# A change to a kernel

A Trainium2 kernel in Tile for eight cores. Each change is traced through the code before it is run; then its result is given, and at the end why.

## The inputs

From the reference program:

~~~python
kernel_name = 'mk_decoder_preln_d1_seqx_r8_758483'
~~~

The reference program's inputs, by name, type and shape, before any split over the cores:

~~~text
x: bfloat16 [16, 56, 128]
ctx_768: bfloat16 [16, 1500, 96]
L0_attn_W_qkv: bfloat16 [128, 384]
L0_attn_b_qkv: bfloat16 [384]
L0_attn_W_out: bfloat16 [128, 128]
L0_attn_b_out: bfloat16 [128]
L0_xattn_Wq: bfloat16 [128, 1024]
L0_xattn_Wkv: bfloat16 [96, 2048]
L0_xattn_Wproj: bfloat16 [1024, 128]
L0_xattn_bproj: bfloat16 [128]
L0_ffn_gate_w: bfloat16 [8, 128]
L0_ffn_ln_gamma: bfloat16 [128]
L0_ffn_ln_beta: bfloat16 [128]
L0_ffn_fc1s: bfloat16 [8, 512, 128]
L0_ffn_b1s: bfloat16 [8, 512]
L0_ffn_fc2s: bfloat16 [8, 128, 512]
L0_ffn_b2s: bfloat16 [8, 128]
~~~

## The kernel

This version passes the check below. Lines that stand in the diff are not repeated here, as marked.

~~~python
# ... lines 1 to 14 stand in the diff
        "x": (m, None, None),
        "ctx_768": (m, None, None),
        "L0_xattn_Wq": (None, m),
# ... lines 18 to 45 stand in the diff
            return ps.tile([p, 2, 512], F32, name=name, tag="S", bufs=2)
        def psO(name):
# ... lines 48 to 114 stand in the diff
            ve = t([128, 1], F32, tag + "ve")
            rs = t([128, 1], F32, tag + "rs")
            V.bn_stats(st[:], src)
            V.bn_aggr(mv[:], st[:])
            V.tensor_scalar(ve[:], mv[:, 1:2], EPS, None, op0=ALU.add)
            G.tensor_tensor(rs[:], ve[:], mhalf[:], ALU.pow)
# ... lines 121 to 157 stand in the diff
        for half in range(2):
            s1 = psS(f"s1{half}")
            for g2 in range(2):
                g = half * 2 + g2
                for b in range(2):
                    T.matmul(s1[64 * b:64 * b + 64, g2, 0:224].rearrange("p (j q) -> p j q", j=4),
# ... lines 164 to 299 stand in the diff
        S.copy(x2T[:], pxt[:])
        st3 = t([128, 6], F32, "st3")
        mv3 = t([128, 2], F32, "mv3")
        V.bn_stats(st3[:], x2[:])
        V.bn_aggr(mv3[:], st3[:])
        ve3 = t([128, 2], F32, "ve3")
        V.tensor_scalar(ve3[:, 0:1], mv3[:, 1:2], EPS, None, op0=ALU.add)
        V.tensor_scalar(ve3[:, 1:2], mv3[:, 1:2], 1.0 + EPS, EPS * EPS, op0=ALU.mult, op1=ALU.add)
        rs3 = t([128, 2], F32, "rs3")
# ... lines 309 to 383 stand in the diff
~~~

## The check

Each version is built for the chip and then run in the instruction-level simulator with its race detector on. The run must end, and the outputs must be finite and agree with the reference within bounds. A version can fail by a data race, a semaphore race, a deadlock, NaN or inf, wrong values, a read of memory that it has not written, or a refusal by the build. The simulator fills memory that was never written with NaN and refuses most reads of bytes that still belong to an earlier tile. Tile gives a tile its slot at its first write; tiles of one tag take their slots in the order in which the code first writes them, while other ready work may be reordered; a deadlock over slots is found when the kernel is built.

## Change 1, to the kernel above

~~~diff
--- before.py
+++ after.py
@@ -1,14 +1,17 @@
 import numpy as np
+import ml_dtypes
 import concourse.bass as bass
 from concourse import mybir
 F32 = mybir.dt.float32
 BF = mybir.dt.bfloat16
+FH = mybir.dt.float16
 ALU = mybir.AluOpType
 ACTF = mybir.ActivationFunctionType
 AX = mybir.AxisListType
+ENG = mybir.EngineType
 EPS = 1e-5
 ALL = [list(range(8))]
-TIE = 1e-10
+TIE = 2.0 ** -37
 def input_shard_spec():
     m = ("core_a", "core_b", "hbm")
     return {
@@ -18,28 +21,42 @@
         "L0_xattn_Wproj": (m, None),
         "L0_ffn_fc1s": (m, None, None),
         "L0_ffn_fc2s": (m, None, None),
+        "L0_ffn_b1s": (m, None),
     }
 def _consts():
-    c = np.zeros((128, 12), np.float32)
     p = np.arange(128)
+    c = np.zeros((128, 24), np.float32)
     for j in range(4):
         c[:, j] = ((p // 8) % 4 == j)
+    c[:, 4] = p < 127
+    c[:, 5] = p == 127
     for e in range(8):
-        c[:, 4 + e] = (p % 8 == e) & (p < 24)
-    idx = np.zeros((8, 128), np.float32)
+        c[:, 8 + e] = ((p < 24) & (p % 8 == e)) | (p == 56) | (p == 57)
+        c[:, 16 + e] = -1.0 * ((p >= 32) & (p < 56) & ((p - 32) % 8 == e))
+    t = np.arange(896)
+    idx = np.stack([-(t // 128) * 128 * TIE, -(t % 128) * TIE]).astype(ml_dtypes.bfloat16)
+    own = np.zeros((8, 2, 128), np.float32)
     for r in range(8):
-        idx[r] = 112 * r + np.where(p < 64, np.minimum(p, 55), 56 + np.minimum(p - 64, 55))
-    return c, idx
+        i = 112 * r + np.where(p < 64, np.minimum(p, 55), 56 + np.minimum(p - 64, 55))
+        own[r, 0], own[r, 1] = (i // 128) * 128 * TIE, (i % 128) * TIE
+    own = np.repeat(own[:, :, None, :], 8, axis=2).astype(ml_dtypes.bfloat16)
+    eo = np.zeros((128, 2, 56), np.float16)
+    for b in range(2):
+        for s in range(56):
+            eo[64 * b + s, s % 2, 28 * b + s // 2] = 1
+    return c, idx, own, eo
 def kernel(tc, ins, outs):
     nc = tc.nc
     V, S, G, T, SY = nc.vector, nc.scalar, nc.gpsimd, nc.tensor, nc.sync
     out = outs[0]
     ins = {k: v[tuple(slice(None) for _ in v.shape)] for k, v in ins.items()}
-    cnp, inp = _consts()
+    cnp, inp, onp, enp = _consts()
     ctab = nc.inline_tensor(cnp, name="ctab")
     itab = nc.inline_tensor(inp, name="itab")
-    pid = G.partition_id()
-    with tc.sbuf_pool(name="sb", bufs=1) as sb, tc.psum_pool(name="ps", bufs=1) as ps:
+    otab = nc.inline_tensor(onp, name="otab")
+    etab = nc.inline_tensor(enp.reshape(128, 112), name="etab")
+    with tc.sbuf_pool(name="sb", bufs=1) as sb, tc.psum_pool(name="ps", bufs=1) as ps, \
+            tc.manual_schedule(engines={ENG.PE, ENG.DVE, ENG.Activation, ENG.SP}):
         def t(shape, dt, name, tag=None, bufs=None):
             return sb.tile(shape, dt, name=name, tag=tag or name, bufs=bufs or 1)
         def psS(name, dt=F32, p=128):
@@ -48,67 +65,56 @@
             return ps.tile([128, 2, 512], F32, name=name, tag="O", bufs=1)
         def psM(shape, dt, name):
             return ps.tile(shape, dt, name=name, tag="M", bufs=2)
+        def gather(dst, src):
+            with tc.collective(replica_groups=ALL, shared_outs=[dst], sems=1) as cc:
+                (rv,) = cc.sems
+                cc.remote_dma_broadcast_einops(dst, src, remote_sem=rv, repeat="R p f -> S p R f")
+                cc.wait_inc(rv, 16, acquire=[dst])
         xs = t([128, 128], BF, "xs")
         V.memset(xs[:], 0.0)
         SY.dma_start(xs[0:56, :], ins["x"][0])
-        SY.dma_start(xs[64:120, :], ins["x"][1])
+        S.dma_start(xs[64:120, :], ins["x"][1])
         wqkv = t([128, 384], BF, "wqkv")
         S.dma_start(wqkv[:], ins["L0_attn_W_qkv"][:, :])
-        rows = t([16, 128], BF, "rows")
-        V.memset(rows[:], 0.0)
-        SY.dma_start(rows[0:3, :], ins["L0_attn_b_qkv"].rearrange("(a b) -> a b", a=3))
-        SY.dma_start(rows[3:4, :], ins["L0_ffn_ln_gamma"].unsqueeze(0))
-        SY.dma_start(rows[4:5, :], ins["L0_ffn_ln_beta"].unsqueeze(0))
-        g8 = t([8, 128], BF, "g8")
-        SY.dma_start(g8[:], ins["L0_ffn_gate_w"][:, :])
-        cst = t([128, 12], F32, "cst")
-        S.dma_start(cst[:], ctab[:, :])
-        bout = t([128, 128], BF, "bout")
-        S.dma_start(bout[:], ins["L0_attn_b_out"].partition_broadcast(128))
-        wout = t([128, 128], BF, "wout")
-        S.dma_start(wout[:], ins["L0_attn_W_out"][:, :])
+        cst = t([128, 24], F32, "cst")
+        SY.dma_start(cst[:], ctab[:, :])
         wq2 = t([128, 128], BF, "wq2")
         SY.dma_start(wq2[:], ins["L0_xattn_Wq"][:, :])
-        wk2 = t([96, 128], BF, "wk2")
-        G.dma_start(wk2[:], ins["L0_xattn_Wkv"][:, bass.ds(pid * 128, 128)])
-        wv2 = t([96, 128], BF, "wv2")
-        G.dma_start(wv2[:], ins["L0_xattn_Wkv"][:, bass.ds(pid * 128 + 1024, 128)])
+        S.preload_act_table(ACTF.Exp)
+        ident = t([128, 128], BF, "ident")
+        V.memset(ident[:], 1.0)
+        G.affine_select(out=ident[:], in_=ident[:], pattern=[[-1, 128]], compare_op=ALU.is_equal, fill=0.0, base=0, channel_multiplier=1)
+        rowp = t([1, 640], BF, "rowp")
+        G.dma_start(rowp[:, 0:384], ins["L0_attn_b_qkv"].unsqueeze(0))
+        pid = G.partition_id()
+        identh = t([128, 128], FH, "identh")
+        mhalf = t([128, 1], F32, "mhalf")
+        V.memset(mhalf[:], -0.5)
+        ones1 = t([1, 128], BF, "ones1")
+        V.memset(ones1[:], 1.0)
+        tm1 = t([1, 128], BF, "tm1")
+        V.memset(tm1[:], 1.0)
+        V.memset(tm1[:].rearrange("p (b s) -> p b s", b=2)[:, :, 56:64], 0.0)
+        v9 = t([128, 16, 9], FH, "v9")
+        V.memset(v9[:, :, 8:9], 0.0)
+        V.memset(v9[0:56, :, 8:9], 1.0)
+        V.memset(v9[64:120, :, 8:9], 1.0)
+        V.tensor_copy(identh[:], ident[:])
+        wout = t([128, 128], BF, "wout")
+        y1 = [t([125, 12, 97], BF, f"y{b}") for b in range(2)]
+        ysrc = [ins["ctx_768"][b].rearrange("(p t) c -> p t c", t=12) for b in range(2)]
+        G.memset(y1[0][:, :, 96:97], 1.0)
+        SY.dma_start(wout[:], ins["L0_attn_W_out"][:, :])
+        SY.dma_start(y1[0][0:112, :, 0:96], ysrc[0][0:112])
+        SY.dma_start(y1[0][112:125, :, 0:96], ysrc[0][112:125])
         wp2 = t([128, 128], BF, "wp2")
         SY.dma_start(wp2[:], ins["L0_xattn_Wproj"][:, :])
-        y1 = []
-        for b in range(2):
-            y = t([125, 12, 97], BF, f"y{b}")
-            G.memset(y[:, :, 96:97], 1.0)
-            src = ins["ctx_768"][b].rearrange("(p t) c -> p t c", t=12)
-            SY.dma_start(y[0:112, :, 0:96], src[0:112])
-            SY.dma_start(y[112:125, :, 0:96], src[112:125])
-            y1.append(y)
-        own = t([128, 1], F32, "own")
-        G.dma_start(own[:], itab[bass.ds(pid, 1), :].rearrange("a p -> p a"))
-        bpj = t([128, 128], BF, "bpj")
-        S.dma_start(bpj[:], ins["L0_xattn_bproj"].partition_broadcast(128))
         f1 = t([128, 4, 128], BF, "f1")
         SY.dma_start(f1[:], ins["L0_ffn_fc1s"][0].rearrange("(c p) d -> p c d", p=128))
         f2 = t([128, 512], BF, "f2")
         SY.dma_start(f2[:], ins["L0_ffn_fc2s"][0])
-        b1r = t([128, 128], BF, "b1r")
-        G.memset(b1r[:], 0.0)
-        SY.dma_start(b1r[0:32, :], ins["L0_ffn_b1s"].rearrange("e (c f) -> (e c) f", f=128))
-        b2r = t([1, 1024], BF, "b2r")
-        SY.dma_start(b2r[:], ins["L0_ffn_b2s"].rearrange("e d -> (e d)").unsqueeze(0))
-        ident = t([128, 128], BF, "ident")
-        V.memset(ident[:], 1.0)
-        G.affine_select(out=ident[:], in_=ident[:], pattern=[[-1, 128]], compare_op=ALU.is_equal, fill=0.0, base=0, channel_multiplier=1)
-        identf = t([128, 128], F32, "identf")
-        G.tensor_copy(identf[:], ident[:])
-        mhalf = t([128, 1], F32, "mhalf")
-        V.memset(mhalf[:], -0.5)
-        ones1 = t([1, 128], BF, "ones1")
-        V.memset(ones1[:], 1.0)
-        v9 = t([128, 16, 9], BF, "v9")
-        V.memset(v9[:], 0.0)
-        V.memset(v9[0:56, :, 8:9], 1.0)
-        V.memset(v9[64:120, :, 8:9], 1.0)
+        wk2 = t([96, 128], BF, "wk2")
+        wv2 = t([96, 128], BF, "wv2")
         def rstd_of(src, tag):
             st = t([128, 6], F32, tag + "st")
             mv = t([128, 2], F32, tag + "mv")
@@ -121,37 +127,30 @@
             return mv, rs
         def norm(src, tag):
             mv, rs = rstd_of(src, tag)
-            xn = t([128, 128], BF, tag + "xn")
+            xn = t([128, 128], FH, tag + "xn")
             V.tensor_scalar(xn[:], src, mv[:, 0:1], rs[:], op0=ALU.subtract, op1=ALU.mult)
             return xn
         xn = norm(xs[:], "l1")
-        pt = psM([128, 128], BF, "pt1")
-        T.transpose(pt[:], xn[:], ident[:])
-        xnT = t([128, 128], BF, "xnT")
+        G.dma_start(wk2[:], ins["L0_xattn_Wkv"][:, bass.ds(pid * 128, 128)])
+        G.dma_start(wv2[:], ins["L0_xattn_Wkv"][:, bass.ds(pid * 128 + 1024, 128)])
+        G.dma_start(rowp[:, 384:512], ins["L0_attn_b_out"].unsqueeze(0))
+        pt = psM([128, 128], FH, "pt1")
+        T.transpose(pt[:], xn[:], identh[:])
+        xnT = t([128, 128], FH, "xnT")
         V.tensor_copy(xnT[:], pt[:])
-        pr = psM([128, 16], BF, "pr")
-        T.transpose(pr[:], rows[:], ident[0:16, 0:16])
-        cols = t([128, 16], F32, "cols")
-        S.copy(cols[:], pr[:])
-        gm = t([8, 1], F32, "gm")
-        V.reduce_sum(gm[:], g8[:], axis=AX.X)
-        V.tensor_scalar(gm[:], gm[:], 1.0 / 128.0, None, op0=ALU.mult)
-        gc = t([8, 128], F32, "gc")
-        V.tensor_scalar(gc[:], g8[:], gm[:], None, op0=ALU.subtract)
-        pgc = psM([128, 8], F32, "pgc")
-        T.transpose(pgc[:], gc[:], identf[0:8, 0:8])
-        gT = t([128, 8], F32, "gT")
-        S.copy(gT[:], pgc[:])
         pqk = psM([128, 2, 128], F32, "pqk")
-        T.matmul(pqk[:, 0, :], lhsT=wqkv[:, 0:128], rhs=xnT[:], start=True, stop=True)
-        T.matmul(pqk[:, 1, :], lhsT=wqkv[:, 128:256], rhs=xnT[:], start=True, stop=True)
+        for i in range(2):
+            T.matmul(pqk[:, i, :], lhsT=wqkv[:, 128 * i:128 * i + 128], rhs=xnT[:], start=True, stop=False)
+            T.matmul(pqk[:, i, :], lhsT=rowp[:, 128 * i:128 * i + 128], rhs=ones1[:], start=False, stop=True)
         pv = psM([128, 128], F32, "pv")
-        T.matmul(pv[:], lhsT=xnT[:], rhs=wqkv[:, 256:384], start=True, stop=True)
-        qm = t([128, 4, 128], BF, "qm")
-        V.scalar_tensor_tensor(out=qm[:], in0=pqk[:, 0, :].unsqueeze(1).to_broadcast([128, 4, 128]), scalar=cols[:, 0:1],
-                               in1=cst[:, 0:4].unsqueeze(2).to_broadcast([128, 4, 128]), op0=ALU.add, op1=ALU.mult)
-        kT = t([128, 128], BF, "kT")
-        S.activation(kT[:], pqk[:, 1, :], ACTF.Identity, bias=cols[:, 1:2])
+        T.matmul(pv[:], lhsT=xnT[:], rhs=wqkv[:, 256:384], start=True, stop=False)
+        T.matmul(pv[:], lhsT=tm1[:], rhs=rowp[:, 256:384], start=False, stop=True)
+        qm = t([128, 4, 128], FH, "qm")
+        kT = t([128, 128], FH, "kT")
+        for j in range(3):
+            V.tensor_scalar(qm[:, j, :], pqk[:, 0, :], cst[:, j:j + 1], None, op0=ALU.mult)
+        S.activation(qm[:, 3, :], pqk[:, 0, :], ACTF.Copy, scale=cst[:, 3:4])
+        S.copy(kT[:], pqk[:, 1, :])
         V.tensor_copy(v9[:, :, 0:8], pv[:].rearrange("p (h d) -> p h d", d=8))
         P1 = t([128, 904], BF, "P1")
         G.memset(P1[:, 896:904], 1.0)
@@ -164,136 +163,226 @@
                              lhsT=kT[32 * g:32 * g + 32, 64 * b:64 * b + 64],
                              rhs=qm[32 * g:32 * g + 32, :, 64 * b:64 * b + 56], start=True, stop=True)
             S.activation(P1[:, half * 448:half * 448 + 448].rearrange("p (g c) -> p g c", g=2), s1[:, :, 0:224], ACTF.Exp)
-        o1 = psM([128, 16, 9], F32, "o1")
-        for h in range(16):
-            for b in range(2):
-                T.matmul(o1[64 * b:64 * b + 64, h, :], lhsT=P1[64 * b:64 * b + 64, h * 56:h * 56 + 64],
-                         rhs=v9[64 * b:64 * b + 64, h, :], start=True, stop=True)
-        rc1 = t([128, 16], F32, "rc1")
-        V.reciprocal(rc1[:], o1[:, :, 8])
-        on1 = t([128, 16, 8], BF, "on1")
-        V.tensor_tensor(on1[:], o1[:, :, 0:8], rc1[:].unsqueeze(2).to_broadcast([128, 16, 8]), ALU.mult)
-        pa = psM([128, 128], BF, "pa")
-        T.transpose(pa[:], on1[:].rearrange("p h d -> p (h d)"), ident[:])
-        aT = t([128, 128], BF, "aT")
-        V.tensor_scalar(aT[:], pa[:], cols[:, 2:3], float(1.0 / np.sqrt(128.0)), op0=ALU.add, op1=ALU.mult)
-        po = psM([128, 128], F32, "po")
-        T.matmul(po[:], lhsT=aT[:], rhs=wout[:], start=True, stop=True)
-        xb = t([128, 128], F32, "xb")
-        G.tensor_tensor(xb[:], xs[:], bout[:], ALU.add)
-        x1 = t([128, 128], F32, "x1")
-        V.tensor_tensor(x1[:], po[:], xb[:], ALU.add)
-        x1b = t([128, 128], F32, "x1b")
-        G.tensor_tensor(x1b[:], x1[:], bpj[:], ALU.add)
-        pw = psM([128, 4, 128], BF, "pw")
+        pw = psM([128, 3, 128], BF, "pw")
         T.transpose(pw[:, 0, :], wq2[:], ident[:])
         T.transpose(pw[:, 1, 0:96], wk2[:], ident[0:96, 0:96])
         T.transpose(pw[:, 2, 0:96], wv2[:], ident[0:96, 0:96])
         wT = t([128, 3, 128], BF, "wT")
         V.tensor_copy(wT[:, 0, :], pw[:, 0, :])
         V.tensor_copy(wT[:, 1:3, 0:96], pw[:, 1:3, 0:96])
-        am = t([128, 448], BF, "am")
-        V.memset(am[:], 0.0)
+        pam = psM([128, 448], F32, "pam")
         for i in range(2):
-            pam = psM([128, 224], F32, f"pam{i}")
             r = slice(64 * i, 64 * i + 64)
-            T.matmul(pam[:, 0:96], lhsT=wT[r, 0, :], rhs=wT[r, 1, 0:96], start=True, stop=True)
-            T.matmul(pam[0:96, 96:224], lhsT=wT[r, 2, 0:96], rhs=wp2[r, :], start=True, stop=True)
-            V.tensor_copy(am[:, 96 * i:96 * i + 96], pam[:, 0:96])
-            V.tensor_copy(am[0:96, 192 + 128 * i:320 + 128 * i], pam[0:96, 96:224])
-        ama = t([128, 8, 448], BF, "ama")
-        with tc.collective(replica_groups=ALL, shared_outs=[ama[:]], sems=1) as cc:
-            (rv,) = cc.sems
-            cc.remote_dma_broadcast_einops(ama[:], am[:], remote_sem=rv, repeat="R p f -> S p R f")
-            cc.wait_inc(rv, 16, acquire=[ama[:]])
-        yT = []
+            T.matmul(pam[:, 96 * i:96 * i + 96], lhsT=wT[r, 0, :], rhs=wT[r, 1, 0:96], start=True, stop=True)
+        aw = t([128, 192], FH, "aw")
+        V.tensor_copy(aw[:], pam[:, 0:192])
+        o1 = psM([128, 16, 9], F32, "o1")
+        for h in range(16):
+            for b in range(2):
+                T.matmul(o1[64 * b:64 * b + 64, h, :], lhsT=P1[64 * b:64 * b + 64, h * 56:h * 56 + 64],
+                         rhs=v9[64 * b:64 * b + 64, h, :], start=True, stop=True)
+        awa = t([128, 8, 192], FH, "awa")
+        gather(awa[:], aw[:])
+        rc1 = t([128, 16], F32, "rc1")
+        V.reciprocal(rc1[:], o1[:, :, 8])
+        V.tensor_scalar(rc1[:], rc1[:], float(1.0 / np.sqrt(128.0)), None, op0=ALU.mult)
+        on1 = t([128, 16, 8], FH, "on1")
+        V.tensor_tensor(on1[:], o1[:, :, 0:8], rc1[:].unsqueeze(2).to_broadcast([128, 16, 8]), ALU.mult)
+        pa = psM([128, 128], FH, "pa")
+        T.transpose(pa[:], on1[:].rearrange("p h d -> p (h d)"), identh[:])
+        aT = t([128, 128], FH, "aT")
+        V.tensor_copy(aT[:], pa[:])
+        po = psM([128, 128], F32, "po")
+        T.matmul(po[:], lhsT=ones1[:], rhs=rowp[:, 384:512], start=True, stop=False)
+        T.matmul(po[:], lhsT=aT[:], rhs=wout[:], start=False, stop=True)
+        x1 = t([128, 128], F32, "x1")
+        V.tensor_tensor(x1[:], po[:], xs[:], ALU.add)
+        yT = [t([96, 12, 128], BF, f"yT{b}") for b in range(2)]
+        def ytrans(b, lo, hi):
+            py = psM([96, 8, 128], BF, f"py{b}{lo}")
+            for k in range(lo, hi):
+                T.transpose(py[:, k - lo, 0:125], y1[b][:, k, 0:96], ident[0:125, 0:125])
+            return py
+        def ycopy(eng, b, lo, hi, py):
+            (eng.copy if eng is S else eng.tensor_copy)(yT[b][:, lo:hi, 0:125], py[:, 0:hi - lo, 0:125])
+        xn2 = norm(x1[:], "l2")
+        py0 = ytrans(0, 0, 4)
+        ycopy(S, 0, 0, 4, py0)
+        pt2 = psM([128, 128], FH, "pt2")
+        T.transpose(pt2[:], xn2[:], identh[:])
+        xn2T = t([128, 128], FH, "xn2T")
+        V.tensor_copy(xn2T[:], pt2[:])
+        qT = t([96, 2, 896], FH, "qT")
+        pq = [psS("pq0"), psO("pq1")]
         for b in range(2):
-            yt = t([96, 12, 128], BF, f"yT{b}")
-            for lo, hi in ((0, 8), (8, 12)):
-                py = psM([96, 8, 128], BF, f"py{b}{lo}")
-                for k in range(lo, hi):
-                    T.transpose(py[:, k - lo, 0:125], y1[b][:, k, 0:96], ident[0:125, 0:125])
-                V.tensor_copy(yt[:, lo:hi, 0:125], py[:, 0:hi - lo, 0:125])
-            yT.append(yt)
-        fT = t([128, 1024], BF, "fT")
-        pf1 = psM([128, 512], BF, "pf1")
-        for c in range(4):
-            T.transpose(pf1[:, 128 * c:128 * c + 128], f1[:, c, :], ident[:])
-        V.tensor_copy(fT[:, 0:512], pf1[:])
-        pf2 = psM([128, 512], BF, "pf2")
-        for c in range(4):
-            T.transpose(pf2[:, 128 * c:128 * c + 128], f2[:, 128 * c:128 * c + 128], ident[:])
-        V.tensor_copy(fT[:, 512:1024], pf2[:])
-        fw = t([128, 8, 1024], BF, "fw")
-        with tc.collective(replica_groups=ALL, shared_outs=[fw[:]], sems=1) as cc:
-            (rv,) = cc.sems
-            cc.remote_dma_broadcast_einops(fw[:], fT[:], remote_sem=rv, repeat="R p f -> S p R f")
-            cc.wait_inc(rv, 16, acquire=[fw[:]])
-        xn2 = norm(x1[:], "l2")
-        pt2 = psM([128, 128], BF, "pt2")
-        T.transpose(pt2[:], xn2[:], ident[:])
-        xn2T = t([128, 128], BF, "xn2T")
-        V.tensor_copy(xn2T[:], pt2[:])
-        xv = xn2T[:].rearrange("p (b s) -> p b s", b=2)[:, :, 0:56]
-        qT = t([96, 2, 896], BF, "qT")
-        for half in range(2):
-            pq = psS(f"pq{half}")
-            for k in range(8):
-                h = half * 8 + k
-                T.matmul(pq[0:96, k // 4, (k % 4) * 112:(k % 4) * 112 + 112].rearrange("p (b s) -> p b s", b=2),
-                         lhsT=ama[:, h // 2, 96 * (h % 2):96 * (h % 2) + 96], rhs=xv, start=True, stop=True)
-            for b in range(2):
-                src = pq[0:96, :, 0:448].rearrange("p a (k b s) -> p a k b s", k=4, b=2)[:, :, :, b, :]
-                dst = qT[:, b, half * 448:half * 448 + 448].rearrange("p (a k s) -> p a k s", a=2, k=4)
-                if b == 0:
-                    V.tensor_copy(dst, src)
-                else:
-                    S.copy(dst, src)
+            for h in range(16):
+                T.matmul(pq[b][0:96, h // 8, (h % 8) * 56:(h % 8) * 56 + 56], lhsT=awa[:, h // 2, 96 * (h % 2):96 * (h % 2) + 96],
+                         rhs=xn2T[:, 64 * b:64 * b + 56], start=True, stop=True)
+            if b == 0:
+                V.tensor_copy(qT[:, 0, 0:448], pq[0][0:96, 0, 0:448])
+                S.copy(qT[:, 0, 448:896], pq[0][0:96, 1, 0:448])
+        V.tensor_copy(qT[:, 1, 0:448], pq[1][0:96, 0, 0:448])
+        V.tensor_copy(qT[:, 1, 448:896], pq[1][0:96, 1, 0:448])
+        G.memset(y1[1][:, :, 95:97], 1.0)
+        SY.dma_start(y1[1][0:112, :, 0:96], ysrc[1][0:112])
+        SY.dma_start(y1[1][112:125, :, 0:96], ysrc[1][112:125])
+        G.dma_start(rowp[:, 512:640], ins["L0_xattn_bproj"].unsqueeze(0))
+        rows2 = t([2, 128], BF, "rows2")
+        SY.dma_start(rows2[0:1, :], ins["L0_ffn_ln_gamma"].unsqueeze(0))
+        SY.dma_start(rows2[1:2, :], ins["L0_ffn_ln_beta"].unsqueeze(0))
+        b1r = t([1, 512], BF, "b1r")
+        SY.dma_start(b1r[:], ins["L0_ffn_b1s"])
+        g8 = t([8, 128], BF, "g8")
+        SY.dma_start(g8[:], ins["L0_ffn_gate_w"][:, :])
+        b2r = t([1, 1024], BF, "b2r")
+        SY.dma_start(b2r[:], ins["L0_ffn_b2s"].rearrange("e d -> (e d)").unsqueeze(0))
+        EO = t([128, 112], FH, "EO")
+        SY.dma_start(EO[:], etab[:, :])
+        spa = t([64, 8, 112], BF, "spa")
+        G.memset(spa[0:32], 0.0)
+        G.memset(spa[32:64], 1.0)
+        SY.dma_start(spa[56:58].rearrange("p r f -> p (r f)"), itab[:, :])
+        sel = t([64, 8, 128], BF, "sel")
+        G.tensor_copy(sel[:], cst[0:64, 8:16].unsqueeze(2).to_broadcast([64, 8, 128]))
+        G.dma_start(sel[58:60].rearrange("p a b -> p (a b)"), otab[bass.ds(pid, 1)].rearrange("r i e f -> (r i) (e f)"))
+        identf = t([128, 128], F32, "identf")
+        G.tensor_copy(identf[:], ident[:])
+        EF = t([128, 112], F32, "EF")
+        G.tensor_copy(EF[:], EO[:])
+        e127 = t([1, 128], BF, "e127")
+        G.memset(e127[:], 0.0)
+        G.memset(e127[:, 127:128], 1.0)
+        C1 = t([128, 128], FH, "C1")
+        G.affine_select(out=C1[:], in_=ident[:], pattern=[[0, 128]], compare_op=ALU.not_equal, fill=-1.0, base=-127, channel_multiplier=1)
+        LW = t([128, 128], FH, "LW")
+        gm = t([8, 1], F32, "gm")
+        gc = t([8, 128], F32, "gc")
+        gT = t([128, 8], F32, "gT")
+        cols = t([128, 2], F32, "cols")
+        mw = t([96, 256], FH, "mw")
+        mwa = t([96, 8, 256], FH, "mwa")
+        fT = t([128, 1024], FH, "fT")
+        fraw = t([128, 512], BF, "fraw")
+        fw = t([128, 8, 1024], FH, "fw")
+        hs = [t([128, 2, 8, 64], FH, f"hs{i}") for i in range(2)]
+        for i in range(2):
+            G.memset(hs[i][:, :, :, 56:64], 0.0)
+        def side(i):
+            if i == 0:
+                py = ytrans(0, 4, 12)
+                ycopy(V, 0, 4, 12, py)
+            elif i == 2:
+                pam2 = psM([128, 448], F32, "pam2")
+                for k in range(2):
+                    r = slice(64 * k, 64 * k + 64)
+                    T.matmul(pam2[0:96, 128 * k:128 * k + 128], lhsT=wT[r, 2, 0:96], rhs=wp2[r, :], start=True, stop=True)
+                V.tensor_copy(mw[:], pam2[0:96, 0:256])
+                gather(mwa[:], mw[:])
+            elif i == 3:
+                pr = psM([128, 2], BF, "pr")
+                T.transpose(pr[:], rows2[:], ident[0:2, 0:2])
+                V.tensor_copy(cols[:], pr[:])
+                V.tensor_scalar(LW[:], C1[:], cols[:, 0:1], None, op0=ALU.mult)
+                V.tensor_copy(LW[:, 127:128], cols[:, 1:2])
+                pf = psM([128, 512], BF, "pf1")
+                for c in range(4):
+                    T.transpose(pf[:, 128 * c:128 * c + 128], f1[:, c, :], ident[:])
+                V.tensor_copy(fraw[:], pf[:])
+            elif i == 4:
+                pf = psM([128, 512], BF, "pf2")
+                for c in range(4):
+                    T.transpose(pf[:, 128 * c:128 * c + 128], f2[:, 128 * c:128 * c + 128], ident[:])
+                V.tensor_copy(fT[:, 512:1024], pf[:])
+            elif i == 5:
+                pf = psM([128, 512], F32, "pf3")
+                T.matmul(pf[:], lhsT=LW[:], rhs=fraw[:], start=True, stop=False)
+                T.matmul(pf[:], lhsT=e127[:], rhs=b1r[:], start=False, stop=True)
+                V.tensor_copy(fT[:, 0:512], pf[:])
+                gather(fw[:], fT[:])
+            elif i == 7:
+                py = ytrans(1, 0, 8)
+                ycopy(V, 1, 0, 8, py)
+            elif i == 8:
+                py = ytrans(1, 8, 12)
+                ycopy(V, 1, 8, 12, py)
+            elif i == 9:
+                V.reduce_sum(gm[:], g8[:], axis=AX.X)
+                V.tensor_scalar(gm[:], gm[:], 1.0 / 128.0, None, op0=ALU.mult)
+                V.tensor_scalar(gc[:], g8[:], gm[:], None, op0=ALU.subtract)
+                pgc = psM([128, 8], F32, "pgc")
+                T.transpose(pgc[:], gc[:], identf[0:8, 0:8])
+                V.tensor_copy(gT[:], pgc[:])
         x2 = t([128, 128], F32, "x2")
-        for b in range(2):
-            oo = psO(f"oo{b}")
-            def pvmm(k, P):
-                for j in range(7):
-                    bank, col = (0, j) if j < 4 else (1, j - 4)
-                    T.matmul(oo[:, bank, col * 97:col * 97 + 97], lhsT=P[:, 128 * j:128 * j + 128], rhs=y1[b][:, k, :],
-                             start=(k == 0 and j in (0, 4)), stop=(k == 11), skip_group_check=True)
-            prev = None
-            for k in range(12):
-                s2 = psS(f"s2{b}_{k}")
-                for i in range(2):
-                    T.matmul(s2[0:125, i, 0:448], lhsT=yT[b][:, k, 0:125], rhs=qT[:, b, 448 * i:448 * i + 448], start=True, stop=True)
-                if prev is not None:
-                    pvmm(*prev)
-                P = t([125, 896], BF, f"P{b}_{k}", tag="P", bufs=3)
-                S.activation(P[:].rearrange("p (a c) -> p a c", a=2), s2[0:125, :, 0:448], ACTF.Exp, scale=0.125)
-                prev = (k, P)
-            pvmm(*prev)
-            rc = t([128, 7], F32, f"rc{b}")
-            on = t([128, 7, 96], BF, f"on{b}")
-            for bank, lo, n in ((0, 0, 4), (1, 4, 3)):
-                o3 = oo[:, bank, 0:97 * n].rearrange("p (j c) -> p j c", c=97)
-                V.reciprocal(rc[:, lo:lo + n], o3[:, :, 96])
-                V.tensor_tensor(on[:, lo:lo + n, :], o3[:, :, 0:96], rc[:, lo:lo + n].unsqueeze(2).to_broadcast([128, n, 96]), ALU.mult)
-            pot = psM([96, 896], BF, f"pot{b}")
+        on = [t([128, 7, 96], FH, f"on{b}") for b in range(2)]
+        oT = [t([96, 904], FH, f"oT{b}") for b in range(2)]
+        rc = [t([128, 7], F32, f"rc{b}") for b in range(2)]
+        oo = {}
+        Ps = {}
+        def smm(b, k):
+            s2 = psS(f"s2{b}_{k}")
+            for i in range(2):
+                T.matmul(s2[0:125, i, 0:448], lhsT=yT[b][:, k, 0:125], rhs=qT[:, b, 448 * i:448 * i + 448], start=True, stop=True)
+            P = t([125, 896], BF, f"P{b}_{k}", tag="P", bufs=5)
+            S.activation(P[:].rearrange("p (a c) -> p a c", a=2), s2[0:125, :, 0:448], ACTF.Exp, scale=0.125)
+            Ps[b, k] = P
+        def pvmm(b, k):
+            if k == 0:
+                oo[b] = psO(f"oo{b}")
+            P = Ps.pop((b, k))
             for j in range(7):
-                T.transpose(pot[:, 128 * j:128 * j + 128], on[:, j, :], ident[:])
-            oT = t([96, 904], BF, f"oT{b}")
-            V.memset(oT[:, 896:904], 0.0)
-            V.tensor_copy(oT[:, 0:896], pot[:])
+                bank, col = (0, j) if j < 4 else (1, j - 4)
+                T.matmul(oo[b][:, bank, col * 97:col * 97 + 97], lhsT=P[:, 128 * j:128 * j + 128], rhs=y1[b][:, k, :],
+                         start=(k == 0 and j in (0, 4)), stop=(k == 11), skip_group_check=True)
+        def normalize(b):
+            o3 = [oo[b][:, bank, 0:97 * n].rearrange("p (j c) -> p j c", c=97) for bank, n in ((0, 4), (1, 3))]
+            V.reciprocal(rc[b][:, 0:4], o3[0][:, :, 96])
+            V.reciprocal(rc[b][:, 4:7], o3[1][:, :, 96])
+            V.tensor_tensor(on[b][:, 0:4, :], o3[0][:, :, 0:96], rc[b][:, 0:4].unsqueeze(2).to_broadcast([128, 4, 96]), ALU.mult)
+            if b == 0:
+                V.tensor_tensor(on[b][:, 4:7, :], o3[1][:, :, 0:96], rc[b][:, 4:7].unsqueeze(2).to_broadcast([128, 3, 96]), ALU.mult)
+            else:
+                for j in range(3):
+                    S.activation(on[b][:, 4 + j, :], o3[1][:, j, 0:96], ACTF.Copy, scale=rc[b][:, 4 + j:5 + j])
+        def otrans(b):
+            pot = psM([96, 896], FH, f"pot{b}")
+            for j in range(7):
+                T.transpose(pot[:, 128 * j:128 * j + 128], on[b][:, j, :], identh[:])
+            if b == 0:
+                V.tensor_copy(oT[b][:, 0:896], pot[:])
+            else:
+                V.tensor_copy(oT[b][:, 0:512], pot[:, 0:512])
+                S.copy(oT[b][:, 512:896], pot[:, 512:896])
+        def project(b):
             px = psM([128, 128], F32, f"px{b}")
             rr = slice(64 * b, 64 * b + 64)
+            T.matmul(px[rr, :], lhsT=ones1[:, 0:64], rhs=rowp[:, 512:640], start=True, stop=False)
             for h in range(16):
-                T.matmul(px[rr, :], lhsT=oT[:, h * 56:h * 56 + 64], rhs=ama[0:96, h // 2, 192 + 128 * (h % 2):320 + 128 * (h % 2)],
-                         start=(h == 0), stop=(h == 15))
-            V.tensor_tensor(x2[rr, :], px[rr, :], x1b[rr, :], ALU.add)
-        tri = t([128, 896], F32, "tri")
-        it32 = t([128, 896], F32, "it32")
-        G.iota(it32[:], pattern=[[1, 896]], base=0, channel_multiplier=0, allow_small_or_imprecise_dtypes=True)
-        V.tensor_scalar(tri[:], it32[:], own[:], -TIE, op0=ALU.is_lt, op1=ALU.mult)
-        selb = t([24, 8], BF, "selb")
-        G.tensor_copy(selb[:], cst[0:24, 4:12])
-        selB = t([24, 8, 128], BF, "selB")
-        G.tensor_copy(selB[:], selb[:].unsqueeze(2).to_broadcast([24, 8, 128]))
+                T.matmul(px[rr, :], lhsT=oT[b][:, h * 56:h * 56 + 64], rhs=mwa[:, h // 2, 128 * (h % 2):128 * (h % 2) + 128],
+                         start=False, stop=(h == 15))
+            V.tensor_tensor(x2[rr, :], px[rr, :], x1[rr, :], ALU.add)
+        for b in range(2):
+            G.memset(oT[b][:, 896:904], 0.0)
+        pend = []
+        for i in range(24):
+            b, k = divmod(i, 12)
+            smm(b, k)
+            pend.append((b, k))
+            lag = 2 if i < 13 else 3
+            while len(pend) > lag:
+                pvmm(*pend.pop(0))
+                if (b, k) and pend and pend[0] == (1, 0):
+                    normalize(0)
+            side(i)
+            if i == 16:
+                otrans(0)
+            if i == 18:
+                project(0)
+        for bk in pend:
+            pvmm(*bk)
+        S.preload_act_table(ACTF.Gelu_apprx_tanh)
+        normalize(1)
+        otrans(1)
+        project(1)
         pxt = psM([128, 128], F32, "pxt")
         T.transpose(pxt[:], x2[:], identf[:])
         x2T = t([128, 128], F32, "x2T")
@@ -309,75 +398,98 @@
         G.tensor_tensor(rs3[:], ve3[:], mhalf[:].to_broadcast([128, 2]), ALU.pow)
         pg = psM([128, 8], F32, "pg")
         T.matmul(pg[:], lhsT=x2T[:], rhs=gT[:], start=True, stop=True)
-        vown = t([128, 8], F32, "vown")
-        S.activation(vown[:], pg[:], ACTF.Tanh, scale=rs3[:, 0:1])
-        V.tensor_scalar(vown[:], vown[:], 1.0, 0.5, op0=ALU.add, op1=ALU.mult)
-        sp = t([128, 24], BF, "sp")
-        r1 = t([128, 16], F32, "r1")
-        V.tensor_copy(sp[:, 0:8], vown[:])
-        V.tensor_tensor(r1[:, 0:8], vown[:], sp[:, 0:8], ALU.subtract)
-        V.tensor_copy(sp[:, 8:16], r1[:, 0:8])
-        V.tensor_tensor(r1[:, 8:16], r1[:, 0:8], sp[:, 8:16], ALU.subtract)
-        V.tensor_copy(sp[:, 16:24], r1[:, 8:16])
-        psp = psM([24, 128], BF, "psp")
-        T.transpose(psp[:], sp[:], ident[:])
-        spT = t([24, 112], BF, "spT")
-        V.tensor_copy(spT[:].rearrange("p (b s) -> p b s", b=2), psp[:].rearrange("p (b s) -> p b s", b=2)[:, :, 0:56])
-        spa = t([24, 8, 112], BF, "spa")
-        with tc.collective(replica_groups=ALL, shared_outs=[spa[:]], sems=1) as cc:
-            (rv,) = cc.sems
-            cc.remote_dma_broadcast_einops(spa[:], spT[:], remote_sem=rv, repeat="R p f -> S p R f")
-            cc.wait_inc(rv, 16, acquire=[spa[:]])
-        z = t([128, 128], BF, "z")
-        V.tensor_scalar(z[:], x2[:], mv3[:, 0:1], rs3[:, 1:2], op0=ALU.subtract, op1=ALU.mult)
-        u = t([128, 128], F32, "u")
-        V.tensor_scalar(u[:], x2[:], mv3[:, 0:1], rs3[:, 0:1], op0=ALU.subtract, op1=ALU.mult)
-        xu = t([128, 128], F32, "xu")
-        G.tensor_tensor(xu[:], x2[:], u[:], ALU.add)
-        pz = psM([128, 128], BF, "pz")
-        T.transpose(pz[:], z[:], ident[:])
-        zT = t([128, 128], BF, "zT")
-        V.tensor_scalar(zT[:], pz[:], cols[:, 3:4], cols[:, 4:5], op0=ALU.mult, op1=ALU.add)
         oe = psO("oe")
         for i in range(2):
             T.matmul(oe[:, i, :], lhsT=ones1[:], rhs=b2r[:, 512 * i:512 * i + 512], start=True, stop=False, skip_group_check=True)
-        def fc2(e, hh):
-            for c in range(4):
-                T.matmul(oe[:, e // 4, (e % 4) * 128:(e % 4) * 128 + 128], lhsT=hh[:, c, :], rhs=fw[:, e, 512 + 128 * c:640 + 128 * c],
-                         start=False, stop=(c == 3), skip_group_check=True)
-        prev = None
+        v3 = t([128, 3, 8], F32, "v3")
+        th = t([128, 8], F32, "th")
+        S.activation(th[:], pg[:], ACTF.Tanh, scale=rs3[:, 0:1])
+        z = t([128, 128], FH, "z")
+        V.tensor_scalar(z[:], x2[:], mv3[:, 0:1], rs3[:, 1:2], op0=ALU.subtract, op1=ALU.mult)
+        V.tensor_scalar(v3[:, 0, :], th[:], 1.0, 0.5, op0=ALU.add, op1=ALU.mult)
+        vb = v3[:].rearrange("p a e -> p (a e)").bitcast(BF).rearrange("p (n two) -> p n two", two=2)[:, :, 1]
+        V.tensor_tensor(v3[:, 1, :], v3[:, 0, :], vb[:, 0:8], ALU.subtract)
+        V.tensor_tensor(v3[:, 2, :], v3[:, 1, :], vb[:, 8:16], ALU.subtract)
+        pz = psM([128, 128], FH, "pz")
+        T.transpose(pz[:], z[:], identh[:])
+        zT = t([128, 128], FH, "zT")
+        S.activation(zT[:], pz[:], ACTF.Identity, scale=cst[:, 4:5], bias=cst[:, 5:6])
+        psp = psM([64, 128], BF, "psp")
+        T.transpose(psp[0:24, :], vb, ident[:])
+        T.transpose(psp[32:56, :], vb, ident[:])
+        spT = t([24, 112], BF, "spT")
+        V.tensor_copy(spT[:].rearrange("p (b s) -> p b s", b=2), psp[0:24, :].rearrange("p (b s) -> p b s", b=2)[:, :, 0:56])
+        gather(spa[0:24], spT[:])
+        V.tensor_tensor(sel[32:56], psp[32:56, :].unsqueeze(1).to_broadcast([24, 8, 128]),
+                        cst[32:56, 16:24].unsqueeze(2).to_broadcast([24, 8, 128]), ALU.mult)
+        u = t([128, 128], F32, "u")
+        xu = t([128, 128], F32, "xu")
+        V.tensor_scalar(u[:], x2[:], mv3[:, 0:1], rs3[:, 0:1], op0=ALU.subtract, op1=ALU.mult)
+        V.tensor_tensor(xu[:], x2[:], u[:], ALU.add)
+        Ev = t([128, 8, 112], FH, "Ev")
         for e in range(8):
-            ph = psM([128, 4, 128], F32, f"ph{e}")
-            T.matmul(ph[:], lhsT=b1r[:], rhs=ident[:, 4 * e:4 * e + 4].unsqueeze(2).to_broadcast([128, 4, 128]), start=True, stop=False, skip_group_check=True)
-            for c in range(4):
-                T.matmul(ph[:, c, :], lhsT=fw[:, e, 128 * c:128 * c + 128], rhs=zT[:], start=False, stop=True, skip_group_check=True)
-            if prev is not None:
-                fc2(*prev)
-            hh = t([128, 4, 128], BF, f"hh{e}", tag="hh", bufs=3)
-            S.activation(hh[:], ph[:], ACTF.Gelu_apprx_tanh)
-            prev = (e, hh)
-        fc2(*prev)
+            G.tensor_scalar(Ev[:, e, :], EO[:], v3[:, 0, e:e + 1], None, op0=ALU.mult)
+        oes = t([128, 8, 128], FH, "oes")
+        zv = zT[:].rearrange("p (b s) -> p b s", b=2)[:, :, 0:56]
+        def fc1(p):
+            ph = psS(f"ph{p}")
+            for e2 in range(2):
+                for c in range(4):
+                    T.matmul(ph[:, e2, 112 * c:112 * c + 112].rearrange("p (b s) -> p b s", b=2),
+                             lhsT=fw[:, 2 * p + e2, 128 * c:128 * c + 128], rhs=zv, start=True, stop=True)
+            S.activation(hs[p % 2][:, :, :, 0:56], ph[:, :, 0:448].rearrange("p a (c s) -> p a c s", s=56), ACTF.Gelu_apprx_tanh)
+        def fc2(p):
+            for e2 in range(2):
+                e = 2 * p + e2
+                hh = hs[p % 2][:, e2].rearrange("p (c b) s -> p c (b s)", b=2)
+                for c in range(4):
+                    T.matmul(oe[:, e // 4, (e % 4) * 128:(e % 4) * 128 + 128], lhsT=hh[:, c, :], rhs=fw[:, e, 512 + 128 * c:640 + 128 * c],
+                             start=False, stop=(c == 3), skip_group_check=True)
         rank = t([128, 8], F32, "rank")
+        dw = t([128, 8, 112], FH, "dw")
+        def dmm(e):
+            dd = psS(f"dd{e}")
+            for i in range(2):
+                T.matmul(dd[:, i, 0:448], lhsT=sel[:, e, :], rhs=spa[:, 4 * i:4 * i + 4, :], start=True, stop=True)
+            return dd
+        def rk(e, dd, act):
+            jk = t([128, 2, 448], BF, f"jk{e}", tag="jka" if act else "jkv", bufs=2)
+            if act:
+                S.activation(jk[:], dd[:, :, 0:448], ACTF.Sign, accum_out=rank[:, e:e + 1])
+            else:
+                V.tensor_scalar(jk[:], dd[:, :, 0:448], 0.0, None, op0=ALU.is_gt, op1=ALU.add, accum_out=rank[:, e:e + 1])
+        def weigh(e, act):
+            V.scalar_tensor_tensor(out=dw[:, e, :], in0=rank[:, e:e + 1].to_broadcast([128, 112]), scalar=-672.0 if act else 111.5,
+                                   in1=Ev[:, e, :], op0=ALU.is_lt, op1=ALU.mult)
+        fc1(0)
+        fc1(1)
+        fc2(0)
+        fc1(2)
+        fc2(1)
+        fc1(3)
+        fc2(2)
+        V.tensor_copy(oes[:, 0:4, :], oe[:, 0, :].rearrange("p (e d) -> p e d", e=4))
+        fc2(3)
+        S.copy(oes[:, 4:8, :], oe[:, 1, :].rearrange("p (e d) -> p e d", e=4))
+        res = psM([56, 2, 128], F32, "res")
+        for i in range(2):
+            T.matmul(res[:, i, :], lhsT=EF[:, 56 * i:56 * i + 56], rhs=xu[:], start=(i == 0), stop=False, skip_group_check=True)
+        def comb(e, stop):
+            for i in range(2):
+                T.matmul(res[:, i, :], lhsT=dw[:, e, 56 * i:56 * i + 56], rhs=oes[:, e, :], start=False, stop=stop, skip_group_check=True)
+        acts = (1, 3, 5)
         for e in range(8):
-            bb = psS(f"bb{e}")
-            for i in range(2):
-                T.matmul(bb[:, i, 0:448], lhsT=selB[:, e, :], rhs=spa[:, 4 * i:4 * i + 4, :], start=True, stop=True)
-            jk = t([128, 2, 448], BF, f"jk{e}", tag="jk", bufs=2)
-            V.scalar_tensor_tensor(out=jk[:], in0=bb[:, :, 0:448], scalar=vown[:, e:e + 1], in1=tri[:].rearrange("p (a c) -> p a c", a=2),
-                                   op0=ALU.subtract, op1=ALU.is_gt, accum_out=rank[:, e:e + 1])
-        w = t([128, 8], F32, "w")
-        V.scalar_tensor_tensor(out=w[:], in0=rank[:], scalar=111.5, in1=vown[:], op0=ALU.is_lt, op1=ALU.mult)
-        acc = xu
-        for e in range(8):
-            last = e == 7
-            na = t([128, 128], BF if last else F32, f"acc{e}", tag="res" if last else "acc", bufs=1 if last else 2)
-            V.scalar_tensor_tensor(out=na[:], in0=oe[:, e // 4, (e % 4) * 128:(e % 4) * 128 + 128], scalar=w[:, e:e + 1], in1=acc[:], op0=ALU.mult, op1=ALU.add)
-            acc = na
-        every = t([128, 8, 128], BF, "every")
-        with tc.collective(replica_groups=ALL, shared_outs=[every[:]], sems=1) as cc:
-            (rv,) = cc.sems
-            cc.remote_dma_broadcast_einops(every[:], acc[:], remote_sem=rv, repeat="R p f -> S p R f")
-            cc.wait_inc(rv, 16, acquire=[every[:]])
-        ov = out.rearrange("(r b) s e -> b s r e", r=8)
-        SY.dma_start(ov[0], every[0:56, :, :])
-        S.dma_start(ov[1], every[64:120, :, :])
+            dd = dmm(e)
+            rk(e, dd, e in acts)
+            if e >= 2:
+                comb(e - 2, False)
+            weigh(e, e in acts)
+        comb(6, False)
+        comb(7, True)
+        ro = t([56, 256], BF, "ro")
+        V.tensor_copy(ro[:, 0:128], res[:, 0, :])
+        S.copy(ro[:, 128:256], res[:, 1, :])
+        every = t([56, 8, 256], BF, "every")
+        gather(every[:], ro[:])
+        ov = out.rearrange("(r b) s e -> r (b s e)", r=8).rearrange("r (p f) -> p r f", f=256)
+        SY.dma_start(ov, every[:])
~~~

### Trace

1. Hunks in order.
 - Header and `_consts`: fp16 added, `TIE` = 2^-37, `cst` [128,24], tables `itab`, `otab`, `etab`.
 - Context: `tc.manual_schedule` for PE, DVE, Activation, SP.
 - Loads: `rowp`, `tm1`, `identh`, `v9`, `y1`; helper `gather`.
 - First attention: biases move into PSUM, `qm`/`kT` become fp16.
 - Weight products: `pam0`/`pam1` become one `pam`, later `pam2`; `am` splits into `aw` and `mw`.
 - Second attention: `side(i)`, `pend`, P bufs 5, `pq1` on tag O.
 - FFN: LayerNorm folded into `fT`, `hs` ping-pong.
 - Routing: `v3`, `spa`/`sel` difference matmul, `Sign` ranks, `res` and `ro`, new output layout.

2. PSUM space. S is 2 x 2 banks, O is 1 x 2, M is 2 x 1: eight. The M tiles `py` (8·128·2 = 2048 B), `pam` (1792 B) and `pot` (896·2 = 1792 B) each fit one bank.

3. Does the value path keep its pad rows? `xs` rows 56:64 are zero, so `xn` is zero there. `tm1` is zeroed at 56:64 of each half, so `pv` is zero there. The ones column of `v9` is set only on 0:56 and 64:120. Columns 0:8 come from `V.tensor_copy(v9[:, :, 0:8], ...)`. The value bias passes through because the weights sum to one; `rc1` carries 1/sqrt(128). Values hold.

4. `G.memset(y1[1][:, :, 95:97], 1.0)` also writes column 95. The two SP DMAs after it in the code write 0:96 on partitions 0:112 and 112:125. Tile tracks the overlapping write, so column 95 ends as data and 96 as ones.

5. Could PE order deadlock on O? `pq1` is read by two V copies before the loop. At i=2 the list exceeds lag 2, and (0,0) pops and takes `oo[0]`. At i=12 the list is [(0,11),(1,0)]. At i=13 the lag is 3 and nothing pops. At i=14 (0,11) pops, `pend[0] == (1, 0)`, and `normalize(0)` is emitted. At i=15 (1,0) pops and takes the O slot after its readers in code order. `oe` follows `normalize(1)`. No cycle.

6. P slots: at i=23 before popping, the outstanding tiles are 20 to 23, four of five. On tag M, each tile's readers are emitted before the second tile after it; for example `res` follows `pz` and `psp`, both already read. `project(0)` at i=18 reads `mwa`, gathered at i=2. These close.

7. LayerNorm folding. `C1` is identity with row 127 all -1, and `LW` multiplies by gamma with column 127 replaced by beta. Row m<127 of `fT` is gamma_m W_m - gamma_127 W_127; row 127 is beta·W plus b1 through `e127`. `zT` is z on rows below 127 and 1 on row 127 through `cst[:, 4:6]`. Since z sums to zero, this equals the old form. `b1r` is [1,512] from the new shard.

8. Rank matmul rows of `sel`/`spa`: 0:24 parts of v_j; 24:32 zero; 32:56 ones against minus own parts; 56:58 index terms with `sel` 1; 58:60 own index with `spa` 1; 60:64 `sel` 0. All 64 rows are written. The truncated bf16 halves split 24 bits exactly into 8+8+8. For `Sign`, the sum is 2r-895: r=111 gives -673, r=112 gives -671, so -672 separates them; 111.5 serves the count form. Correct.

9. Output: `eo` sends token (b,s) to row 28b+s//2, half s%2, so `ro` row m holds tokens 2m and 2m+1. 56·256 = 14336 = 2·56·128. `start=(i == 0)` clears the bank of `res` once and the second half overwrites where bits are clear. `hs` tails are zeroed; `fc1(2)` reuses `hs[0]` after `fc2(0)`. These hold.

10. Do two engines meet in one bank? `qm` on V and S reads `pqk`; `pot1` is read by V and S. Two different engines within one tensor are serialised by Tile, as the Tile rules say. This does not cover two PE writes, so those need their own look.

11. PE writes by row tile. The unchanged code has `T.matmul(s1[64 * b:64 * b + 64, g2, 0:224]...` with `kT[32 * g:32 * g + 32, ...]`: row groups of one tile land in different banks through g2. In `o1`, row tiles 0 and 64 write partitions 0:64 and 64:128, different quadrants.
 The removed code was `pam = psM([128, 224], F32, f"pam{i}")` inside the loop: one tile, hence one bank, per row half.
 The new code makes `pam` once and runs `T.matmul(pam[:, 96 * i:96 * i + 96], lhsT=wT[r, 0, :], rhs=wT[r, 1, 0:96], ...)` with r = 0:64, then 64:128.
 Trip i=0: K=64 from partition 0, output partitions 0:128, bytes 0:384. Trip i=1: K=64 from partition 64, output partitions 0:128, bytes 384:768 of the same 2 KiB bank, in all four quadrants.

12. Is anything between them? The two are neighbours on PE, the only reader is `V.tensor_copy(aw[:], pam[:, 0:192])` after both, and no tile change intervenes. The Trainium skill's TensorE page says matmuls on different row groups run concurrently, starting about 4 ns apart; start and completion order do not keep their streams apart. Its PSUM page says different row tiles may not access one bank at once, that this raises `PSUM_COLLISION` when they share bank and quadrant, and that software must order them. Tile gives only queue order here; disjoint columns do not help.

13. The same pattern recurs in `side(2)`: `pam2[0:96, 128 * k:128 * k + 128]` with `wT[r, 2, 0:96]` and `wp2[r, :]`, r = 0:64 then 64:128, both on quadrants 0 to 2 of one bank. Elsewhere, `po`, `pqk`, `pf3`, `oe` and `px` mix a K=1 matmul at row 0 with one that also starts at row 0, so those share rows and cannot overlap. `dd` uses row tile 0 only.

14. Weighing: the arithmetic, slots and layouts closed. What remains is the merged `pam`, met first, then `pam2`: two row tiles writing one bank and quadrant with no ordering between them. The forecast is a PSUM bank conflict at `pam`. The doubt is whether the check flags two writes from the same engine.

Verdict before the run: it fails with a data race (chance of passing: 42 in 100).

### Result

The version failed with a data race.

~~~text
concourse.bass_interp.WorkerRaceCondition: Worker process crashed during simulation: 1 (exit code 1), 2 (exit code 1), 3 (exit code 1), 4 (exit code 1), 5 (exit code 1), 6 (exit code 1), 7 (exit code 1), 8 (exit code 1)
Worker 1 raised bass_rust.PsumBankConflict: PSUM bank conflict (core 0): PE WRITE(pam_202) and the earlier PE WRITE(pam_202) both use PSUM bank 1, partitions 0-31, and nothing orders them: the earlier instruction is PE instruction #38 and engine PE is only synchronized with PE instructions through #36. PSUM collision: two Tensor Engine matmuls from different row tiles (stationary operands at SBUF partitions 0 and 64, tiling mode 64x128) write the same PSUM bank quadrant (partitions 0-127 and 0-127) without ordering. The PE array runs different row tiles of one tiling mode concurrently; on trn2 [cut]
Prior Instruction I-203 :  PE Matmult wait:S[DVE_88]>=21 out=[dt.float32@pam_202_set:[[448, 128], [1, 96]]] in=[dt.bfloat16@wT_199_set+128:[[384, 64], [1, 96]], dt.bfloat16@wT_199_set:[[384, 64], [1, 128]]] start_tensor_calc=True stop_tensor_calc=True tile_size=(64, 128) tile_position=(0, 0) ldweights=False  layer=timed_kernel
Current Instruction I-204 :  PE Matmult out=[dt.float32@pam_202_set+96:[[448, 128], [1, 96]]] in=[dt.bfloat16@wT_199_set+24704:[[384, 64], [1, 96]], dt.bfloat16@wT_199_set+24576:[[384, 64], [1, 128]]] start_tensor_calc=True stop_tensor_calc=True tile_size=(64, 128) tile_position=(64, 0) ldweights=False  update:S[PE_88]+=2 layer=timed_kernel
Prior Instruction Traceback:
File "kernel.py", line 176, in kernel
T.matmul(pam[:, 96 * i:96 * i + 96], lhsT=wT[r, 0, :], rhs=wT[r, 1, 0:96], start=True, stop=True)
~~~

## Trying a fix

Step 11 found this. PE I-203 and I-204 are its trips i=0 and i=1: `wT` from partitions 0 and 64, columns 0 and 96 of `pam_202`, both in bank 1. PE instruction #38 is synchronised only through #36. Step 13's `pam2` repeats it. Here, for `pam` and `pam2`, each row tile gets its own PSUM tile.

~~~diff
--- before.py
+++ after.py
@@ -171,10 +171,10 @@
         V.tensor_copy(wT[:, 0, :], pw[:, 0, :])
         V.tensor_copy(wT[:, 1:3, 0:96], pw[:, 1:3, 0:96])
-        pam = psM([128, 448], F32, "pam")
+        aw = t([128, 192], FH, "aw")
         for i in range(2):
+            pam = psM([128, 96], F32, f"pam{i}")
             r = slice(64 * i, 64 * i + 64)
-            T.matmul(pam[:, 96 * i:96 * i + 96], lhsT=wT[r, 0, :], rhs=wT[r, 1, 0:96], start=True, stop=True)
-        aw = t([128, 192], FH, "aw")
-        V.tensor_copy(aw[:], pam[:, 0:192])
+            T.matmul(pam[:], lhsT=wT[r, 0, :], rhs=wT[r, 1, 0:96], start=True, stop=True)
+            V.tensor_copy(aw[:, 96 * i:96 * i + 96], pam[:])
         o1 = psM([128, 16, 9], F32, "o1")
         for h in range(16):
@@ -273,9 +273,9 @@
                 ycopy(V, 0, 4, 12, py)
             elif i == 2:
-                pam2 = psM([128, 448], F32, "pam2")
                 for k in range(2):
+                    pam2 = psM([96, 128], F32, f"pam2{k}")
                     r = slice(64 * k, 64 * k + 64)
-                    T.matmul(pam2[0:96, 128 * k:128 * k + 128], lhsT=wT[r, 2, 0:96], rhs=wp2[r, :], start=True, stop=True)
-                V.tensor_copy(mw[:], pam2[0:96, 0:256])
+                    T.matmul(pam2[:], lhsT=wT[r, 2, 0:96], rhs=wp2[r, :], start=True, stop=True)
+                    V.tensor_copy(mw[:, 128 * k:128 * k + 128], pam2[:])
                 gather(mwa[:], mw[:])
             elif i == 3:
~~~

Tag M has two one-bank slots, so the two row tiles now write different banks in both places. Each copy stands in its own trip, so a later M tile waits only for readers already issued, and PSUM stays at eight banks. The same columns of `aw` and `mw` are filled. The remaining risk is a later race or an out-of-bound value that this early stop hid; the trace's arithmetic makes that less likely than a pass. Chance of passing: 86 in 100.

The patched version passed the check.

The run confirms that two tiles in each place pass the check; the patched version was not run on a chip. The patch cures the fault at `pam`; it gives up the merged tile and its single copy into `aw`, and likewise into `mw`. The `pam2` hunk was not tested alone. "PE instruction #38 is synchronised only through #36" is misread: #38 is the earlier instruction, and engine PE is synchronised only through #36.

## Why change 1 failed

The deciding rule is in the message and on the Trainium skill's PSUM page: different row tiles may not write one bank and quadrant at once, and software must order them. In the kernel before the change, `psM([128, 224], F32, f"pam{i}")` gave each row half its own tile, and two live tiles never share a bank.

The fault is real on a chip too: the page measures error 1004 for such writes at 4 or more fp32 columns per matmul, and these have 96.

The trace in hindsight. Steps 11 and 12 decided it, and they hold. The closing doubt of step 14, whether two writes by one engine are flagged, is settled: they are. The `pam2` of step 13 breaks the same rule on quadrants 0 to 2, but the failing run stopped at `pam` and never reported it; the patched version gives each row half its own tile there as well. The pop schedule of step 5, the Sign sums -673 and -671 of step 8 and the 14336 elements of step 9 recount correctly.

To carry over. When a change merges per-row-half PSUM tiles into one, list for each bank and quadrant the start partitions of the matmul operands that write it. Two matmuls from different row tiles of one tiling mode, such as 0 and 64 here, with nothing but queue order between them need separate banks or quadrants, or an ordering, even when their columns are disjoint.
